# A change to a kernel

A Trainium2 kernel in Tile for eight cores. Each change is traced through the code before it is run; then its result is given, and at the end why.

## The inputs

From the reference program:

~~~python
kernel_name = 'mk_seq_postln_d1_jaxref_r4_91a93c'
~~~

The reference program's inputs, by name, type and shape, before any split over the cores:

~~~text
L0_attn_x: bfloat16 [16, 512, 256]
L0_attn_Wq: bfloat16 [256, 256]
L0_attn_Wk: bfloat16 [256, 256]
L0_attn_Wv: bfloat16 [256, 256]
L0_attn_gq: bfloat16 [16]
L0_attn_gk: bfloat16 [16]
L0_attn_Wo: bfloat16 [256, 256]
L0_attn_bo: bfloat16 [256]
L0_attn_ln_w: bfloat16 [256]
L0_attn_ln_b: bfloat16 [256]
L0_ffn_ln_gamma: bfloat16 [256]
L0_ffn_ln_beta: bfloat16 [256]
L0_ffn_mu: bfloat16 [256, 16, 16]
L0_ffn_scale: bfloat16 [1]
L0_ffn_w1: bfloat16 [16, 256, 64]
L0_ffn_b1: bfloat16 [16, 64]
L0_ffn_w2: bfloat16 [16, 64, 256]
L0_ffn_b2: bfloat16 [16, 256]
~~~

## The kernel

This version passes the check below.

~~~python
import contextlib
import numpy as np
import ml_dtypes
from concourse import mybir, bass
from concourse.libnrt import get_dma_mask_from_physical, PhysicalAddress, logical_to_physical_core_id
A = mybir.ActivationFunctionType
O = mybir.AluOpType
X = mybir.AxisListType.X
BF = mybir.dt.bfloat16
F32 = mybir.dt.float32
THRESH = 0.29514
SHARP = 15.0
EPS = 1e-5
def input_shard_spec():
    return {"L0_attn_x": (("core_a", "core_b", "hbm"), None, None)}
T_HI = float(np.float32(THRESH).astype(ml_dtypes.bfloat16))
T_LO = THRESH - T_HI
def _consts():
    p = np.arange(128)
    a = np.zeros((128, 262), np.float32)
    a[:, 0:128] = np.eye(128)
    a[:, 128:256] = (p[:, None] // 16 == p[None, :] // 16)
    for q in range(2):
        mine = (p // 16) % 2 == q
        a[:, 256 + q] = mine
        a[:, 258 + q] = ~mine & (p % 16 < 2)
        a[:, 260 + q] = np.where(mine, 0.0, np.where(p % 16 == 0, -T_HI, np.where(p % 16 == 1, -T_LO, 0.0)))
    b = np.zeros((128, 768), np.float32)
    s = np.arange(256)
    b[0:8, 0:256] = (p[0:8, None] == s[None, :] // 32)
    b[0:16, 256:512] = (p[0:16, None] == s[None, :] // 16)
    b[0:16, 512:640] = (p[0:16, None] == p[None, :] % 16)
    r = p
    head = 4 * ((r % 32) // 16) + r // 32
    b[:, 640:768] = (p[:, None] // 16 == head[None, :])
    return a.astype(ml_dtypes.bfloat16), b.astype(ml_dtypes.bfloat16)
class Counted:
    def __init__(self, eng):
        self.eng, self.cols = eng, 0
    def matmul(self, out, lhsT, rhs, **kw):
        self.cols += int(np.prod(rhs.shape[1:]))
        return self.eng.matmul(out, lhsT=lhsT, rhs=rhs, **kw)
    def transpose(self, out, in_, ident):
        self.cols += 128
        return self.eng.transpose(out, in_, ident)
def kernel(tc, ins, outs):
    nc = tc.nc
    I = {k.replace("L0_", ""): v for k, v in ins.items()}
    out = outs[0]
    x = I["attn_x"]
    V, S, G = nc.vector, nc.scalar, nc.gpsimd
    T = Counted(nc.tensor)
    ET_ = mybir.EngineType
    with contextlib.ExitStack() as es:
        cp = es.enter_context(tc.tile_pool(name="const", bufs=1))
        wk = es.enter_context(tc.tile_pool(name="work", bufs=2))
        ps = es.enter_context(tc.tile_pool(name="psum", bufs=1, space=bass.MemoryType.PSUM))
        es.enter_context(tc.manual_schedule(engines={ET_.Activation, ET_.PE}))
        banks = {"sc": [ps.tile([128, 1024], F32, name=f"sc{i}") for i in range(2)],
                 "av": [ps.tile([128, 512], F32, name=f"av{i}") for i in range(2)],
                 "mi": [ps.tile([128, 512], F32, name=f"mi{i}") for i in range(2)]}
        turn = {k: 0 for k in banks}
        def psum(kind, shape, dt):
            t = banks[kind][turn[kind] % 2]
            turn[kind] += 1
            n = int(np.prod(shape[1:]))
            ap = t[:] if dt == F32 else t[:].bitcast(dt)
            ap = ap[0:shape[0], 0:n]
            if len(shape) == 3:
                ap = ap.rearrange("p (a b) -> p a b", a=shape[1])
            elif len(shape) == 4:
                ap = ap.rearrange("p (a b c) -> p a b c", a=shape[1], b=shape[2])
            return ap
        def misc(shape, dt=F32):
            return psum("mi", shape, dt)
        def avt(shape, dt=F32):
            return psum("av", shape, dt)
        def big(shape, dt=F32):
            return psum("sc", shape, dt)
        ca, cb = _consts()
        ctab = nc.inline_tensor(ca)
        ctab2 = nc.inline_tensor(cb)
        xt = [cp.tile([128, 4, 256], BF, name=f"x{b}") for b in range(2)]
        xTt = [cp.tile([128, 2, 512], BF, name=f"xT{b}") for b in range(2)]
        xr = [x[b].rearrange("(c p) d -> p c d", p=128) for b in range(2)]
        ct = cp.tile([128, 262], BF, name="ct")
        cu = cp.tile([128, 768], BF, name="cu")
        wqk = cp.tile([128, 2, 512], BF, name="wqk")
        wv = cp.tile([128, 2, 256], BF, name="wv")
        wo = cp.tile([128, 2, 256], BF, name="wo")
        cols = cp.tile([128, 4], BF, name="cols")
        g16 = cp.tile([16, 2], BF, name="g16")
        nc.sync.dma_start(out=xt[0][:, 0:2, :], in_=xr[0][:, 0:2, :])
        S.dma_start(out=ct[:], in_=ctab[:, :])
        nc.sync.dma_start(out=wqk[:, :, 0:256], in_=I["attn_Wq"].rearrange("(k p) n -> p k n", p=128))
        S.dma_start(out=wqk[:, :, 256:512], in_=I["attn_Wk"].rearrange("(k p) n -> p k n", p=128))
        S.preload_act_table_set("natural_log_exp_and_others")
        with nc.allow_non_contiguous_dma(reason="small columns"):
            G.dma_start(out=cols[:, 0:2], in_=I["attn_ln_w"].rearrange("(k p) -> p k", p=128))
            G.dma_start(out=cols[:, 2:4], in_=I["attn_ln_b"].rearrange("(k p) -> p k", p=128))
            G.dma_start(out=g16[:, 0:1], in_=I["attn_gq"].rearrange("(p o) -> p o", o=1))
            G.dma_start(out=g16[:, 1:2], in_=I["attn_gk"].rearrange("(p o) -> p o", o=1))
        nc.sync.dma_start(out=xt[0][:, 2:4, :], in_=xr[0][:, 2:4, :])
        nc.sync.dma_start_transpose(out=xTt[0][:], in_=x[0])
        nc.sync.dma_start(out=wv[:], in_=I["attn_Wv"].rearrange("(k p) n -> p k n", p=128))
        nc.sync.dma_start(out=cu[:], in_=ctab2[:, :])
        nc.sync.dma_start(out=xt[1][:], in_=xr[1])
        nc.sync.dma_start_transpose(out=xTt[1][:], in_=x[1])
        wor = I["attn_Wo"].rearrange("(g q c d) n -> c q d g n", g=2, q=2, c=4, d=16)
        for c in range(4):
            for q in range(2):
                nc.sync.dma_start(out=wo[32 * c + 16 * q:32 * c + 16 * q + 16], in_=wor[c, q])
        rows = cp.tile([128, 3, 256], BF, name="rows")
        for i, k in enumerate(("attn_bo", "ffn_ln_gamma", "ffn_ln_beta")):
            nc.sync.dma_start(out=rows[:, i, :], in_=I[k].rearrange("(o d) -> o d", o=1).to_broadcast([128, 256]))
        scl = cp.tile([128, 1], BF, name="scl")
        nc.sync.dma_start(out=scl[:], in_=I["ffn_scale"].rearrange("(o d) -> o d", o=1).to_broadcast([128, 1]))
        mu = cp.tile([128, 2, 256], BF, name="mu")
        nc.sync.dma_start(out=mu[:], in_=I["ffn_mu"].rearrange("(k p) e s -> p k (e s)", p=128))
        w1 = cp.tile([128, 2, 16, 64], BF, name="w1")
        for k in range(2):
            nc.sync.dma_start(out=w1[:, k], in_=I["ffn_w1"].rearrange("e (k p) h -> k p e h", p=128)[k])
        w2 = cp.tile([128, 8, 256], BF, name="w2")
        nc.sync.dma_start(out=w2[:], in_=I["ffn_w2"].rearrange("(q two) h d -> (two h) q d", two=2))
        b1 = cp.tile([8, 128], BF, name="b1")
        nc.sync.dma_start(out=b1[:], in_=I["ffn_b1"].rearrange("(q two) h -> q (two h)", two=2))
        b2 = cp.tile([16, 256], BF, name="b2")
        nc.sync.dma_start(out=b2[:], in_=I["ffn_b2"][:, :])
        ident = ct[:, 0:128]
        bd = ct[:, 128:256]
        sel8 = cu[0:8, 0:256]
        sel16 = cu[0:16, 256:512]
        epst = cp.tile([128, 1], F32, name="epst")
        V.memset(epst[:], EPS)
        ones = cp.tile([128, 128], BF, name="ones")
        V.memset(ones[:], 1.0)
        mk = cp.tile([128, 6], F32, name="mk")
        V.tensor_copy(mk[:], ct[:, 256:262])
        colf = cp.tile([128, 4], F32, name="colf")
        mhalf = cp.tile([128, 8], F32, name="mhalf")
        G.memset(mhalf[:], -0.5)
        onesf = cp.tile([128, 128], F32, name="onesf")
        G.memset(onesf[:], 1.0)
        every, vpad, hbd = [], [], []
        U32 = mybir.dt.uint32
        I32 = mybir.dt.int32
        for b in range(2):
            vp = cp.tile([128, 4, 2, 256], BF, name=f"vpad{b}")
            G.memset(vp[:].bitcast(U32), 0)
            vpad.append(vp)
        for b in range(2):
            h_ = cp.tile([128, 8, 32], BF, name=f"hbd{b}")
            G.memset(h_[:].bitcast(U32), 0)
            hbd.append(h_)
        for b in range(2):
            every.append(cp.tile([128, 7, 1024], BF, name=f"every{b}"))
        qT = [[cp.tile([128, 2, 512], BF, name=f"qT{b}{p}") for p in range(2)] for b in range(2)]
        kT = [[cp.tile([128, 2, 512], BF, name=f"kT{b}{p}") for p in range(2)] for b in range(2)]
        gs = [cp.tile([128, 2, 512], BF, name=f"gs{b}") for b in range(2)]
        xb = [cp.tile([128, 4, 256], F32, name=f"xb{b}") for b in range(2)]
        gqm = [cp.tile([128, 128], BF, name=f"gqm{p}") for p in range(2)]
        gkm = [cp.tile([128, 8], BF, name=f"gkm{p}") for p in range(2)]
        mus = cp.tile([128, 2, 256], BF, name="mus")
        wvp = cp.tile([128, 2, 256], BF, name="wvp")
        for k in range(2):
            for g in range(2):
                G.tensor_copy(wvp[:, k, 128 * g:128 * g + 128].rearrange("p (c q d) -> p q c d", c=4, q=2),
                              wv[:, k, 128 * g:128 * g + 128].rearrange("p (q c d) -> p q c d", c=4, q=2))
        sclf = cp.tile([128, 1], F32, name="sclf")
        st = [dict() for _ in range(2)]
        def newton(dst, src, n, pool=False):
            y = dst
            t = wk.tile([128, n], F32, name=f"nt{n}")
            V.tensor_scalar(y.bitcast(I32), src.bitcast(I32), 1, None, O.arith_shift_right)
            V.tensor_scalar(y.bitcast(I32), y.bitcast(I32), -1, 0x5F3759DF, O.mult, O.add)
            for _ in range(3):
                if pool:
                    G.tensor_tensor(t[:], y, y, O.mult)
                    G.tensor_tensor(t[:], t[:], src, O.mult)
                    G.tensor_scalar(t[:], t[:], -0.5, 1.5, O.mult, O.add)
                    G.tensor_tensor(y, t[:], y, O.mult)
                else:
                    V.tensor_tensor(t[:], y, y, O.mult)
                    V.scalar_tensor_tensor(t[:], t[:], -0.5, src, O.mult, O.mult)
                    V.scalar_tensor_tensor(y, t[:], 1.5, y, O.add, O.mult)
        def h16(ap):
            return ap.rearrange("p (h d) -> p h d", d=16)
        def prologue0():
            stats = cp.tile([128, 4, 6], F32, name="stats0")
            mv = cp.tile([128, 4, 2], F32, name="mv0")
            lv = cp.tile([128, 4], F32, name="lv0")
            rs = cp.tile([128, 4], F32, name="rs0")
            xh = wk.tile([128, 4, 256], BF, name="xh0", tag="t_xh", bufs=1)
            xnT = wk.tile([128, 2, 512], BF, name="xnT0", tag="t_xnT", bufs=1)
            sq = wk.tile([128, 4, 512], F32, name="sq0", tag="t_sq", bufs=1)
            ss = cp.tile([128, 128], F32, name="ss0")
            rn = cp.tile([128, 128], F32, name="rn0")
            qkh = wk.tile([128, 4, 512], BF, name="qkh0", tag="t_qkh", bufs=1)
            pqs = []
            def lnorm(h):
                for c in (2 * h, 2 * h + 1):
                    V.bn_stats(stats[:, c, :], xt[0][:, c, :])
                    V.bn_aggr(mv[:, c, :], stats[:, c, :])
                s2 = slice(2 * h, 2 * h + 2)
                S.activation(lv[:, s2], mv[:, s2, 1], A.Ln, bias=epst[:])
                S.activation(rs[:, s2], lv[:, s2], A.Exp, scale=-0.5)
                if h == 0:
                    V.tensor_copy(colf[:], cols[:])
            def project(h):
                for c in (2 * h, 2 * h + 1):
                    V.tensor_scalar(xh[:, c, :], xt[0][:, c, :], mv[:, c, 0:1], rs[:, c:c + 1], O.subtract, O.mult)
                for k in range(2):
                    tn = misc([128, 256], BF)
                    for ci in range(2):
                        T.transpose(tn[:, ci * 128:(ci + 1) * 128], xh[:, 2 * h + ci, k * 128:(k + 1) * 128], ident)
                    dst = xnT[:, k, h * 256:(h + 1) * 256]
                    if k == 0:
                        V.tensor_scalar(dst, tn[:], colf[:, 0:1], colf[:, 2:3], O.mult, O.add)
                    else:
                        S.activation(dst, tn[:], A.Identity, scale=colf[:, 1:2], bias=colf[:, 3:4])
                for ci in range(2):
                    c = 2 * h + ci
                    pq = (avt if h == 0 else misc)([128, 512])
                    for k in range(2):
                        T.matmul(pq[:], lhsT=xnT[:, k, c * 128:(c + 1) * 128], rhs=wqk[:, k, :], start=k == 0, stop=k == 1)
                    S.activation(sq[:, c, :], pq[:], A.Square)
                    pqs.append(pq)
            def norm(h):
                for c in (2 * h, 2 * h + 1):
                    V.tensor_reduce(ss[:, c * 32:(c + 1) * 32], h16(sq[:, c, :]), X, O.add)
                sl = slice(64 * h, 64 * h + 64)
                V.tensor_scalar_max(ss[:, sl], ss[:, sl], 1e-24)
                if h == 0:
                    S.activation(rn[:, sl], ss[:, sl], A.Ln)
                    S.activation(rn[:, sl], rn[:, sl], A.Exp, scale=-0.5)
                    S.preload_act_table(A.Sigmoid)
                else:
                    newton(rn[:, sl], ss[:, sl], 64)
                for ci in range(2):
                    c = 2 * h + ci
                    V.tensor_tensor(h16(qkh[:, c, :]), h16(pqs[2 * h + ci][:]),
                                    rn[:, c * 32:(c + 1) * 32].unsqueeze(2).to_broadcast([128, 32, 16]), O.mult)
            def back(h):
                if h == 0:
                    tq, tk = big([128, 2, 256], BF), big([128, 2, 256], BF)
                else:
                    tq, tk = avt([128, 2, 256], BF), avt([128, 2, 256], BF)
                for g in range(2):
                    for ci in range(2):
                        T.transpose(tq[:, g, ci * 128:(ci + 1) * 128], qkh[:, 2 * h + ci, g * 128:(g + 1) * 128], ident)
                    for ci in range(2):
                        T.transpose(tk[:, g, ci * 128:(ci + 1) * 128], qkh[:, 2 * h + ci, 256 + g * 128:256 + (g + 1) * 128], ident)
                yield
                for g in range(2):
                    for p in range(2):
                        dk = kT[0][p][:, g, h * 256:(h + 1) * 256]
                        V.tensor_scalar(dk, tk[:, g, :], mk[:, p:p + 1], mk[:, 4 + p:5 + p], O.mult, O.add)
                    for p in range(2):
                        dq = qT[0][p][:, g, h * 256:(h + 1) * 256]
                        if h == 0:
                            S.activation(dq, tq[:, g, :], A.Identity, scale=mk[:, p:p + 1], bias=mk[:, 2 + p:3 + p])
                        else:
                            V.tensor_scalar(dq, tq[:, g, :], mk[:, p:p + 1], mk[:, 2 + p:3 + p], O.mult, O.add)
            return lnorm, project, norm, back
        def gate_consts():
            pg = avt([128, 2])
            T.matmul(pg[:], lhsT=cu[0:16, 512:640], rhs=g16[:], start=True, stop=True)
            gc = cp.tile([128, 2], F32, name="gc")
            V.tensor_copy(gc[:], pg[:])
            for p in range(2):
                gm = cp.tile([128, 2], F32, name=f"gm{p}")
                V.tensor_scalar(gm[:], gc[:], mk[:, p:p + 1], None, O.mult)
                V.tensor_scalar(gqm[p][:], cu[:, 640:768], gm[:, 0:1], None, O.mult)
                V.tensor_scalar(gkm[p][:], cu[:, 640:768].rearrange("p (h d) -> p h d", d=16)[:, :, 0], gm[:, 1:2], None, O.mult)
        def values(b):
            for c2 in range(2):
                pg = misc([128, 2, 2, 8])
                for c in range(2):
                    cc = c2 * 2 + c
                    for g in range(2):
                        for p in range(2):
                            T.matmul(pg[:, c, g, :], lhsT=kT[b][p][:, g, cc * 128:(cc + 1) * 128], rhs=gkm[p][:], start=p == 0, stop=p == 1)
                gk = wk.tile([128, 2, 16], F32, name="gk")
                V.tensor_copy(gk[:], pg.rearrange("p c g h -> p c (g h)"))
                pv = misc([128, 2, 256])
                for c in range(2):
                    cc = c2 * 2 + c
                    for k in range(2):
                        T.matmul(pv[:, c, :], lhsT=xTt[b][:, k, cc * 128:(cc + 1) * 128], rhs=wvp[:, k, :], start=k == 0, stop=k == 1)
                for q in range(2):
                    dst = vpad[b][:, c2 * 2:c2 * 2 + 2, q, :].rearrange("p c (h q d) -> p c h q d", q=2, d=16)[:, :, :, q, :]
                    sv = pv.rearrange("p c (h q d) -> p c h q d", q=2, d=16)[:, :, :, q, :]
                    sg = gk[:].rearrange("p c (h q) -> p c h q", q=2)[:, :, :, q].unsqueeze(3).to_broadcast([128, 2, 8, 16])
                    V.tensor_tensor(dst, sv, sg, O.mult)
                yield
        def gates(b):
            for g in range(2):
                pg = misc([128, 512])
                for p in range(2):
                    T.matmul(pg[:], lhsT=gqm[p][:], rhs=qT[b][p][:, g, :], start=p == 0, stop=p == 1)
                V.tensor_copy(gs[b][:, g, :], pg[:])
                yield
            for c in range(4):
                G.tensor_tensor(xb[b][:, c, :], xt[b][:, c, :], rows[:, 0, :], O.add)
        def prologue1():
            b = 1
            stats = cp.tile([128, 4, 6], F32, name="stats1")
            mv = cp.tile([128, 4, 2], F32, name="mv1")
            ve = cp.tile([128, 4], F32, name="ve1")
            rs = cp.tile([128, 4], F32, name="rs1")
            xh = wk.tile([128, 4, 256], BF, name="xh1", tag="t_xh", bufs=1)
            xhT = cp.tile([128, 4, 2, 128], BF, name="xhT1")
            xnT = wk.tile([128, 2, 512], BF, name="xnT1", tag="t_xnT", bufs=1)
            for c in range(4):
                V.bn_stats(stats[:, c, :], xt[b][:, c, :])
                V.bn_aggr(mv[:, c, :], stats[:, c, :])
            V.tensor_scalar(ve[:], mv[:, :, 1], EPS, None, O.add)
            G.tensor_tensor(rs[:], ve[:], mhalf[:, 0:4], O.pow)
            yield
            for c in range(4):
                V.tensor_scalar(xh[:, c, :], xt[b][:, c, :], mv[:, c, 0:1], rs[:, c:c + 1], O.subtract, O.mult)
            nc.sync.dma_start_transpose(out=xhT[:].rearrange("p c k t -> p (c k) t"), in_=xh[:].rearrange("p c d -> p (c d)"))
            yield
            for k in range(2):
                V.tensor_scalar(xnT[:, k, :].rearrange("p (c t) -> p c t", c=4), xhT[:, :, k, :], colf[:, k:k + 1], colf[:, 2 + k:3 + k], O.mult, O.add)
            ss = cp.tile([128, 128], F32, name="ss1")
            rn = cp.tile([128, 128], F32, name="rn1")
            qr = wk.tile([128, 4, 512], F32, name="qr1", tag="t_sq", bufs=1)
            qkh = wk.tile([128, 4, 512], BF, name="qkh1", tag="t_qkh", bufs=1)
            qkT = cp.tile([128, 4, 4, 128], BF, name="qkT1")
            for c in range(4):
                pq = misc([128, 512])
                for k in range(2):
                    T.matmul(pq[:], lhsT=xnT[:, k, c * 128:(c + 1) * 128], rhs=wqk[:, k, :], start=k == 0, stop=k == 1)
                V.tensor_copy(qr[:, c, :], pq[:])
                sq = wk.tile([128, 512], BF, name="sq1")
                G.tensor_tensor(sq[:], qr[:, c, :], qr[:, c, :], O.mult)
                V.tensor_reduce(ss[:, c * 32:(c + 1) * 32], h16(sq[:]), X, O.add)
                yield
            for h in range(2):
                hs = slice(64 * h, 64 * h + 64)
                V.tensor_scalar_max(ss[:, hs], ss[:, hs], 1e-24)
                newton(rn[:, hs], ss[:, hs], 64, True)
                for c in (2 * h, 2 * h + 1):
                    V.tensor_tensor(h16(qkh[:, c, :]), h16(qr[:, c, :]),
                                    rn[:, c * 32:(c + 1) * 32].unsqueeze(2).to_broadcast([128, 32, 16]), O.mult)
                cs = slice(2 * h, 2 * h + 2)
                nc.sync.dma_start_transpose(out=qkT[:, cs].rearrange("p c k t -> p (c k) t"), in_=qkh[:, cs, :].rearrange("p c d -> p (c d)"))
                for p in range(2):
                    for (dst, off, cc) in ((kT, 2, 4), (qT, 0, 2)):
                        eng = G if p == 0 else V
                        eng.tensor_scalar(dst[b][p][:, :, 256 * h:256 * h + 256].rearrange("p g (c t) -> p c g t", c=2), qkT[:, cs, off:off + 2, :], mk[:, p:p + 1], mk[:, cc + p:cc + p + 1], O.mult, O.add)
            yield
        avs = {}
        def scores(b, th, g, s, jp):
            t0 = th * 256
            sc = big([128, 2, 2, 256])
            for par in range(2):
                for jj in range(2):
                    j = jp * 2 + jj
                    T.matmul(sc[:, jj, par, :], lhsT=kT[b][par][32 * j:32 * j + 32, g, s * 128:(s + 1) * 128],
                             rhs=qT[b][par][32 * j:32 * j + 32, g, t0:t0 + 256], start=True, stop=True, tile_position=(32 * j, 0))
            rt = wk.tile([128, 2, 2, 256], BF, name="rt", tag="rt", bufs=14)
            S.activation(rt[:], sc[:], A.Sigmoid, scale=SHARP)
            return rt
        def gather(b, th, g, s, jp, rt):
            key = (b, th, g)
            if key not in avs:
                avs[key] = [avt([128, 512]), 0]
            av, n = avs[key]
            av = av[:, 0:256]
            for jj in range(2):
                for par in range(2):
                    c = 2 * jj + par
                    T.matmul(av[32 * c:32 * c + 32, :], lhsT=vpad[b][:, s, jp, g * 128 + 32 * c:g * 128 + 32 * c + 32],
                             rhs=rt[:, jj, par, :], start=n == 0, stop=n == 7, tile_position=(0, 32 * c))
            avs[key][1] = n + 1
            if n == 7:
                if g == 0:
                    st[b][f"coll{th}"] = cp.tile([128, 2, 256], BF, name=f"coll{b}{th}")
                V.tensor_tensor(st[b][f"coll{th}"][:, g, :], av[:], gs[b][:, g, th * 256:th * 256 + 256], O.mult)
        def post(b, th, tail=False):
            d = st[b]
            if th == 0:
                d["x1"] = cp.tile([128, 4, 256], F32, name=f"x1{b}")
                d["xn"] = cp.tile([128, 4, 256], BF, name=f"xn{b}")
                d["xuT"] = cp.tile([128, 2, 512], BF, name=f"xuT{b}")
            coll = d[f"coll{th}"]
            xu = wk.tile([128, 2, 256], BF, name="xu")
            for cc in range(2):
                c = th * 2 + cc
                py = misc([128, 256])
                for g in range(2):
                    T.matmul(py[:], lhsT=coll[:, g, cc * 128:(cc + 1) * 128], rhs=wo[:, g, :], start=g == 0, stop=g == 1)
                z = wk.tile([128, 256], F32, name="z")
                V.tensor_tensor(z[:], py[:], xb[b][:, c, :], O.add)
                stt = wk.tile([128, 6], F32, name="stt")
                mv = wk.tile([128, 2], F32, name="mvz")
                V.bn_stats(stt[:], z[:])
                V.bn_aggr(mv[:], stt[:])
                vv = wk.tile([128, 2], F32, name="vv")
                V.tensor_scalar(vv[:, 0:1], mv[:, 1:2], EPS, None, O.add)
                V.tensor_scalar(vv[:, 1:2], mv[:, 1:2], 1.0 + EPS, EPS * EPS, O.mult, O.add)
                rr = wk.tile([128, 2], F32, name="rr")
                G.tensor_tensor(rr[:], vv[:], mhalf[:, 0:2], O.pow)
                xg = wk.tile([128, 256], F32, name="xg")
                V.scalar_tensor_tensor(xg[:], z[:], mv[:, 0:1], rows[:, 1, :], O.subtract, O.mult)
                xn = d["xn"][:, c, :]
                V.scalar_tensor_tensor(xn, xg[:], rr[:, 1:2], rows[:, 2, :], O.mult, O.add)
                junk = wk.tile([128, 256], F32, name="junk")
                sq = wk.tile([128, 1], F32, name="sqs")
                if tail:
                    S.activation(junk[:], xn, A.Square, accum_out=sq[:])
                else:
                    V.scalar_tensor_tensor(junk[:], xn, 1.0, xn, O.mult, O.mult, accum_out=sq[:])
                V.tensor_scalar_max(sq[:], sq[:], 1e-24)
                rn = wk.tile([128, 1], F32, name="rn2")
                G.tensor_tensor(rn[:], sq[:], mhalf[:, 0:1], O.pow)
                V.tensor_scalar(xu[:, cc, :], xn, rn[:], None, O.mult)
                G.tensor_scalar(d["x1"][:, c, :], z[:], mv[:, 0:1], rr[:, 0:1], O.subtract, O.mult)
                yield
            d["xu"] = xu
        def post_t(b, th, dma=False):
            d = st[b]
            xu = d["xu"]
            if not dma:
                tp = misc([128, 2, 256], BF)
                for k in range(2):
                    for cc in range(2):
                        T.transpose(tp[:, k, cc * 128:(cc + 1) * 128], xu[:, cc, k * 128:(k + 1) * 128], ident)
                V.tensor_copy(d["xuT"][:, :, th * 256:th * 256 + 256], tp[:])
            else:
                for cc in range(2):
                    c = th * 2 + cc
                    nc.sync.dma_start_transpose(out=d["xuT"][:, :, c * 128:(c + 1) * 128], in_=xu[:, cc, :])
        def prep_mu():
            V.tensor_copy(sclf[:], scl[:])
            m2 = wk.tile([128, 2, 256], BF, name="m2")
            G.tensor_tensor(m2[:], mu[:], mu[:], O.mult)
            pn = misc([128, 2])
            for sh in range(2):
                for k in range(2):
                    T.matmul(pn[:, sh:sh + 1], lhsT=m2[:, k, sh * 128:(sh + 1) * 128], rhs=ones[:, 0:1], start=k == 0, stop=k == 1)
            nm = wk.tile([128, 2], F32, name="nm")
            V.tensor_scalar_max(nm[:], pn[:], 1e-24)
            rm = wk.tile([128, 2], F32, name="rm")
            G.tensor_tensor(rm[:], nm[:], mhalf[:, 0:2], O.pow)
            V.tensor_scalar(rm[:], rm[:], sclf[:], None, O.mult)
            yield
            dg = wk.tile([128, 2, 128], F32, name="dgm")
            pr = misc([128, 256])
            for sh in range(2):
                V.tensor_scalar(dg[:, sh, :], ident, rm[:, sh:sh + 1], None, O.mult)
                T.matmul(pr[:, sh * 128:(sh + 1) * 128], lhsT=onesf[:], rhs=dg[:, sh, :], start=True, stop=True)
            for k in range(2):
                V.tensor_tensor(mus[:, k, :], mu[:, k, :], pr[:], O.mult)
            for q in range(8):
                G.tensor_scalar(w2[:, q, :], w2[:, q, :], 0.5, None, O.mult)
            yield
        def logT(dst, b, sh, stop=True):
            for k in range(2):
                T.matmul(dst, lhsT=mus[:, k, sh * 128:(sh + 1) * 128], rhs=st[b]["xuT"][:, k, :], start=k == 0, stop=stop and k == 1)
        def ffn_a(b, tail=False):
            d = st[b]
            xuT = d["xuT"]
            nr = wk.tile([128, 4], F32, name="nr")
            d["dr"] = dr = wk.tile([128, 4, 128], BF, name="dr")
            d["ncx"] = ncx = wk.tile([128, 2], F32, name="ncx")
            if tail:
                d["LT"] = LT = big([128, 2, 512])
                for sh in range(2):
                    logT(LT[:, sh, :], b, sh)
                V.tensor_reduce(ncx[:], LT[:], X, O.max, negate=True)
            else:
                for sh in range(2):
                    LT = misc([128, 512])
                    logT(LT[:], b, sh)
                    V.tensor_reduce(ncx[:, sh:sh + 1], LT[:], X, O.max, negate=True)
                    yield
            for c2 in range(2):
                L = misc([128, 2, 256])
                for c in range(2):
                    for k in range(2):
                        T.matmul(L[:, c, :], lhsT=xuT[:, k, (c2 * 2 + c) * 128:(c2 * 2 + c + 1) * 128], rhs=mus[:, k, :], start=k == 0, stop=k == 1)
                V.tensor_reduce(nr[:, c2 * 2:c2 * 2 + 2], L[:], X, O.max, negate=True)
                for c in range(2):
                    V.tensor_scalar(dr[:, c2 * 2 + c, :], ident, nr[:, c2 * 2 + c:c2 * 2 + c + 1], None, O.mult)
                yield
        def exp_mm(b, tail=False):
            d = st[b]
            if tail:
                LT = [d["LT"][:, 0, :], d["LT"][:, 1, :]]
            else:
                LT = []
                for sh in range(2):
                    t = misc([128, 512])
                    logT(t[:], b, sh)
                    LT.append(t[:])
            L2 = big([128, 2, 512])
            for sh in range(2):
                logT(L2[:, sh, :], b, sh, stop=False)
                T.matmul(L2[:, sh, :], lhsT=ones[:], rhs=d["dr"][:].rearrange("p c n -> p (c n)"), start=False, stop=True)
            d["LTs"], d["L2"] = LT, L2
        def exps(b):
            d = st[b]
            LT, L2 = d["LTs"], d["L2"]
            d["ET"] = wk.tile([128, 2, 512], BF, name="ET", bufs=1)
            d["CT"] = wk.tile([128, 2, 512], BF, name="CT", bufs=1)
            d["den"] = wk.tile([128, 2], F32, name="den")
            S.preload_act_table(A.Exp)
            for sh in range(2):
                S.activation(d["ET"][:, sh, :], LT[sh], A.Exp, bias=d["ncx"][:, sh:sh + 1], accum_out=d["den"][:, sh:sh + 1])
            S.activation(d["CT"][:], L2[:], A.Exp)
            S.preload_act_table(A.Sigmoid)
        def ffn_b(b, tail=False):
            d = st[b]
            ET, CT, den, xn = d["ET"], d["CT"], d["den"], d["xn"]
            rd = wk.tile([128, 2], F32, name="rd")
            E = wk.tile([128, 2, 4, 128], BF, name="E", bufs=1)
            V.reciprocal(rd[:], den[:])
            for sh in range(2):
                V.tensor_scalar(ET[:, sh, :], ET[:, sh, :], rd[:, sh:sh + 1], None, O.mult)
                if tail:
                    te = misc([128, 4, 128], BF)
                    for c in range(4):
                        T.transpose(te[:, c, :], ET[:, sh, c * 128:(c + 1) * 128], ident)
                    if sh == 0:
                        V.tensor_copy(E[:, sh], te[:])
                    else:
                        S.copy(E[:, sh], te[:])
            if not tail:
                nc.sync.dma_start_transpose(out=E[:].rearrange("p a c t -> p (a c) t"), in_=ET[:].rearrange("p a n -> p (a n)"))
            yield
            sT = wk.tile([128, 2, 256], BF, name="sT")
            for k in range(2):
                pst = misc([128, 256])
                for c in range(4):
                    T.matmul(pst[:].rearrange("p (a s) -> p a s", a=2), lhsT=xn[:, c, k * 128:(k + 1) * 128], rhs=E[:, :, c, :], start=c == 0, stop=c == 3)
                if tail and k == 1:
                    S.copy(sT[:, k, :], pst[:])
                else:
                    V.tensor_copy(sT[:, k, :], pst[:])
            yield
            hp = misc([128, 8, 32])
            T.matmul(hp[:].rearrange("p a b -> p (a b)"), lhsT=b1[:], rhs=sel8, start=True, stop=False, skip_group_check=True)
            for q in range(8):
                for k in range(2):
                    T.matmul(hp[:, q, :], lhsT=w1[:, k, 2 * q:2 * q + 2, :].rearrange("p a b -> p (a b)"), rhs=sT[:, k, 32 * q:32 * q + 32], start=False, stop=k == 1, skip_group_check=True)
            d["hp"] = hp
            cs = misc([128, 4])
            for c in range(4):
                for sh in range(2):
                    T.matmul(cs[:, c:c + 1], lhsT=CT[:, sh, c * 128:(c + 1) * 128], rhs=ones[:, 0:1], start=sh == 0, stop=sh == 1)
            d["rc"] = wk.tile([128, 4], F32, name="rc")
            V.reciprocal(d["rc"][:], cs[:])
            yield
        def erf(b):
            d = st[b]
            d["er"] = wk.tile([128, 8, 32], F32, name="er")
            S.activation(d["er"][:], d["hp"][:], A.Erf, scale=float(1.0 / np.sqrt(2.0)))
        def ffn_c(b, tail=False):
            d = st[b]
            er, hp, CT, rc, x1 = d["er"], d["hp"], d["CT"], d["rc"], d["x1"]
            for i in range(2):
                V.scalar_tensor_tensor(hbd[b][64 * i:64 * i + 64, :, 16 * i:16 * i + 16], er[64 * i:64 * i + 64, :, 16 * i:16 * i + 16], 1.0,
                                       hp[64 * i:64 * i + 64, :, 16 * i:16 * i + 16], O.add, O.mult)
            so = misc([128, 2, 256])
            for sh in range(2):
                T.matmul(so[:, sh, :], lhsT=sel16[:, sh * 128:(sh + 1) * 128], rhs=b2[:], start=sh == 0, stop=False, skip_group_check=True)
            for q in range(8):
                r = 32 * (q % 4)
                T.matmul(so[r:r + 32, q // 4, :], lhsT=hbd[b][:, q, :], rhs=w2[:, q, :], start=False, stop=True, skip_group_check=True, tile_position=(0, r))
            sos = wk.tile([128, 2, 256], BF, name="sos")
            V.tensor_copy(sos[:], so[:])
            yield
            d["fin"] = fin = cp.tile([128, 4, 256], BF, name=f"fin{b}")
            for c in range(4):
                po = avt([128, 256]) if tail and c % 2 else misc([128, 256])
                for sh in range(2):
                    T.matmul(po[:], lhsT=CT[:, sh, c * 128:(c + 1) * 128], rhs=sos[:, sh, :], start=sh == 0, stop=sh == 1)
                z = wk.tile([128, 256], F32, name="z2")
                V.scalar_tensor_tensor(z[:], po[:], rc[:, c:c + 1], x1[:, c, :], O.mult, O.add)
                stt = wk.tile([128, 6], F32, name="stt2")
                mv = wk.tile([128, 2], F32, name="mvz2")
                V.bn_stats(stt[:], z[:])
                V.bn_aggr(mv[:], stt[:])
                vv = wk.tile([128, 1], F32, name="vv2")
                V.tensor_scalar(vv[:], mv[:, 1:2], EPS, None, O.add)
                rr = wk.tile([128, 1], F32, name="rr2")
                G.tensor_tensor(rr[:], vv[:], mhalf[:, 0:1], O.pow)
                V.tensor_scalar(fin[:, c, :], z[:], mv[:, 0:1], rr[:], O.subtract, O.mult)
                yield
        def send(cc_, b, slot, c0, c1):
            fin = st[b]["fin"]
            for arm in tc.SwitchCoreId([ET_.Pool], n=128):
                r = arm.logical % 8
                if r == 0:
                    if slot == 0:
                        cc_.wait_entry_barrier(synchronizes=[every[b][:]])
                    cc_.wait_inc(cc_.sems[slot], 80, acquire=[every[b][:, :, c0 * 256:c1 * 256]])
                    continue
                dst = PhysicalAddress.from_phys(logical_to_physical_core_id(arm.logical - r))
                m = get_dma_mask_from_physical(int(arm) % 128, dst.phys)
                cc_.remote_dma(every[b][:, r - 1, c0 * 256:c1 * 256], fin[:, c0:c1, :].rearrange("p c d -> p (c d)"),
                               remote_sem=cc_.sems[slot], pid=dst.pnc, routing_id=dst.rid, dma_engine_mask=m)
        def store(b, c0, c1):
            fin = st[b]["fin"]
            nc.sync.dma_start(out=out[b].rearrange("(c p) d -> p c d", p=128)[:, c0:c1, :], in_=fin[:, c0:c1, :])
            for r in range(1, 8):
                nc.sync.dma_start(out=out[2 * r + b].rearrange("(c p) d -> p c d", p=128)[:, c0:c1, :],
                                  in_=every[b][:, r - 1, c0 * 256:c1 * 256].rearrange("p (c d) -> p c d", d=256))
        def run(gen):
            for _ in gen:
                pass
        warm = cp.tile([128, 512], BF, name="warm")
        V.memset(warm[:].bitcast(U32), 0)
        wp = big([128, 2, 512])
        for i in range(9):
            T.matmul(wp[:, i % 2, :], lhsT=warm[:, 0:128], rhs=warm[:], start=True, stop=True)
        lnorm, project, norm, back = prologue0()
        lnorm(0)
        lnorm(1)
        project(0)
        project(1)
        order = []
        for b in range(2):
            order += [(b, 0, g, s, jp) for g in range(2) for s in range(2) for jp in range(2)]
            order += [(b, 0, g, s, jp) for g in range(2) for s in range(2, 4) for jp in range(2)]
            order += [(b, 1, g, s, jp) for g in range(2) for s in range(4) for jp in range(2)]
        rts, done = {}, [0]
        def sc_(i):
            if i < 64:
                rts[i] = scores(*order[i])
        def av_(hi):
            while done[0] < min(hi, 64):
                gather(*order[done[0]], rts.pop(done[0]))
                done[0] += 1
        def nothing():
            pass
        def nx(gen):
            next(gen, None)
        def spin(n, dst=None):
            for _ in range(n):
                nc.tensor.matmul(dst, lhsT=warm[:, 0:128], rhs=warm[:, 0:256], start=False, stop=True, skip_group_check=True)
        for i in range(14):
            T.matmul(wp[:, i % 2, :], lhsT=warm[:, 0:128], rhs=warm[:], start=True, stop=True)
        norm(0)
        b0 = back(0)
        nx(b0)
        nx(b0)
        sc_(0)
        norm(1)
        plan = {}
        def at(slot, fn, *args):
            plan.setdefault(slot, []).append((fn, args))
        p1, v0, v1, ga0, ga1, pm = prologue1(), values(0), values(1), gates(0), gates(1), prep_mu()
        bk = back(1)
        po = {(b, th): post(b, th, (b, th) == (1, 1)) for b in range(2) for th in range(2)}
        fa = [ffn_a(0), ffn_a(1, True)]
        fb = [ffn_b(0), ffn_b(1, True)]
        fc = [ffn_c(0), ffn_c(1, True)]
        at(0, gate_consts)
        at(2, nx, bk)
        at(2, nx, bk)
        at(7, nx, v0)
        at(9, nx, v0)
        at(11, nx, ga0)
        at(12, nx, ga0)
        at(12, nx, ga0)
        at(8, nx, p1)
        at(8, nx, p1)
        for i in (13, 14, 15, 16, 17):
            at(i, nx, p1)
        at(18, nx, pm)
        at(20, nx, pm)
        at(21, nx, po[0, 0])
        at(22, nx, po[0, 0])
        at(22, nx, po[0, 0])
        at(23, post_t, 0, 0, True)
        at(28, nx, v1)
        at(30, nx, v1)
        for i in (31, 32, 32):
            at(i, nx, ga1)
        at(35, nx, po[0, 1])
        at(36, nx, po[0, 1])
        at(36, nx, po[0, 1])
        at(42, post_t, 0, 1)
        for i in (43, 44, 45, 46, 46):
            at(i, nx, fa[0])
        at(48, exp_mm, 0)
        at(48, exps, 0)
        at(48, nx, fb[0])
        at(52, nx, po[1, 0])
        at(53, nx, po[1, 0])
        at(53, nx, po[1, 0])
        at(54, post_t, 1, 0, True)
        at(55, nx, fb[0])
        at(57, nx, fb[0])
        at(58, erf, 0)
        at(60, nx, fc[0])
        for i in (62, 63, 63, 63):
            at(i, nx, fc[0])
        for i in range(64):
            early = []
            for fn, args in early:
                fn(*args)
            sc_(i + 1)
            if i == 8:
                for b in range(2):
                    G.memset(every[b][:].bitcast(U32), 0)
            T.cols = 0
            for fn, args in plan.get(i, []):
                fn(*args)
            if i >= 10 and i % 2 == 0:
                av_(min(i, 2 * (i - 9)))
            key = order[done[0] - 1][:3] if done[0] else None
            if key and avs[key][1] < 8 and T.cols < 400:
                spin(2 if T.cols < 200 else 1, avs[key][0][:, 256:512])
            elif i < 6:
                spin(3, banks["av"][1][:, 256:512])
        with tc.collective(replica_groups=[list(range(8))], shared_outs=[every[0][:]], sems=1) as cc_:
            send(cc_, 0, 0, 0, 4)
        store(0, 0, 4)
        av_(64)
        run(po[1, 1])
        post_t(1, 1)
        run(fa[1])
        exp_mm(1, True)
        exps(1)
        run(fb[1])
        erf(1)
        run(fc[1])
        with tc.collective(replica_groups=[list(range(8))], shared_outs=[every[1][:]], sems=2, stream="late") as cc_:
            send(cc_, 1, 0, 0, 2)
            send(cc_, 1, 1, 2, 4)
        store(1, 0, 2)
        store(1, 2, 4)
~~~

## The check

Each version is built for the chip and then run in the instruction-level simulator with its race detector on. The run must end, and the outputs must be finite and agree with the reference within bounds. A version can fail by a data race, a semaphore race, a deadlock, NaN or inf, wrong values, a read of memory that it has not written, or a refusal by the build. The simulator fills memory that was never written with NaN and refuses most reads of bytes that still belong to an earlier tile. Tile gives a tile its slot at its first write; tiles of one tag take their slots in the order in which the code first writes them, while other ready work may be reordered; a deadlock over slots is found when the kernel is built.

## Change 1, to the kernel above

~~~diff
--- before.py
+++ after.py
@@ -28,7 +28,7 @@
     b = np.zeros((128, 768), np.float32)
     s = np.arange(256)
     b[0:8, 0:256] = (p[0:8, None] == s[None, :] // 32)
-    b[0:16, 256:512] = (p[0:16, None] == s[None, :] // 16)
+    b[0:16, 256:512] = 2.0 * (p[0:16, None] == s[None, :] // 16)
     b[0:16, 512:640] = (p[0:16, None] == p[None, :] % 16)
     r = p
     head = 4 * ((r % 32) // 16) + r // 32
@@ -126,6 +126,11 @@
         nc.sync.dma_start(out=b1[:], in_=I["ffn_b1"].rearrange("(q two) h -> q (two h)", two=2))
         b2 = cp.tile([16, 256], BF, name="b2")
         nc.sync.dma_start(out=b2[:], in_=I["ffn_b2"][:, :])
+        ztab = nc.inline_tensor(np.zeros((128, 1024), ml_dtypes.bfloat16))
+        every = [cp.tile([128, 7, 1024], BF, name=f"every{b}") for b in range(2)]
+        for b in range(2):
+            for r in range(7):
+                nc.sync.dma_start(out=every[b][:, r, :], in_=ztab[:, :])
         ident = ct[:, 0:128]
         bd = ct[:, 128:256]
         sel8 = cu[0:8, 0:256]
@@ -141,7 +146,7 @@
         G.memset(mhalf[:], -0.5)
         onesf = cp.tile([128, 128], F32, name="onesf")
         G.memset(onesf[:], 1.0)
-        every, vpad, hbd = [], [], []
+        vpad, hbd = [], []
         U32 = mybir.dt.uint32
         I32 = mybir.dt.int32
         for b in range(2):
@@ -152,8 +157,6 @@
             h_ = cp.tile([128, 8, 32], BF, name=f"hbd{b}")
             G.memset(h_[:].bitcast(U32), 0)
             hbd.append(h_)
-        for b in range(2):
-            every.append(cp.tile([128, 7, 1024], BF, name=f"every{b}"))
         qT = [[cp.tile([128, 2, 512], BF, name=f"qT{b}{p}") for p in range(2)] for b in range(2)]
         kT = [[cp.tile([128, 2, 512], BF, name=f"kT{b}{p}") for p in range(2)] for b in range(2)]
         gs = [cp.tile([128, 2, 512], BF, name=f"gs{b}") for b in range(2)]
@@ -318,11 +321,11 @@
             G.tensor_tensor(rs[:], ve[:], mhalf[:, 0:4], O.pow)
             yield
             for c in range(4):
-                V.tensor_scalar(xh[:, c, :], xt[b][:, c, :], mv[:, c, 0:1], rs[:, c:c + 1], O.subtract, O.mult)
+                G.tensor_scalar(xh[:, c, :], xt[b][:, c, :], mv[:, c, 0:1], rs[:, c:c + 1], O.subtract, O.mult)
             nc.sync.dma_start_transpose(out=xhT[:].rearrange("p c k t -> p (c k) t"), in_=xh[:].rearrange("p c d -> p (c d)"))
             yield
             for k in range(2):
-                V.tensor_scalar(xnT[:, k, :].rearrange("p (c t) -> p c t", c=4), xhT[:, :, k, :], colf[:, k:k + 1], colf[:, 2 + k:3 + k], O.mult, O.add)
+                G.tensor_scalar(xnT[:, k, :].rearrange("p (c t) -> p c t", c=4), xhT[:, :, k, :], colf[:, k:k + 1], colf[:, 2 + k:3 + k], O.mult, O.add)
             ss = cp.tile([128, 128], F32, name="ss1")
             rn = cp.tile([128, 128], F32, name="rn1")
             qr = wk.tile([128, 4, 512], F32, name="qr1", tag="t_sq", bufs=1)
@@ -454,8 +457,6 @@
                 T.matmul(pr[:, sh * 128:(sh + 1) * 128], lhsT=onesf[:], rhs=dg[:, sh, :], start=True, stop=True)
             for k in range(2):
                 V.tensor_tensor(mus[:, k, :], mu[:, k, :], pr[:], O.mult)
-            for q in range(8):
-                G.tensor_scalar(w2[:, q, :], w2[:, q, :], 0.5, None, O.mult)
             yield
         def logT(dst, b, sh, stop=True):
             for k in range(2):
@@ -571,7 +572,7 @@
                 r = 32 * (q % 4)
                 T.matmul(so[r:r + 32, q // 4, :], lhsT=hbd[b][:, q, :], rhs=w2[:, q, :], start=False, stop=True, skip_group_check=True, tile_position=(0, r))
             sos = wk.tile([128, 2, 256], BF, name="sos")
-            V.tensor_copy(sos[:], so[:])
+            V.tensor_scalar(sos[:], so[:], 0.5, None, O.mult)
             yield
             d["fin"] = fin = cp.tile([128, 4, 256], BF, name=f"fin{b}")
             for c in range(4):
@@ -612,6 +613,8 @@
         def run(gen):
             for _ in gen:
                 pass
+        def nx(gen):
+            next(gen, None)
         warm = cp.tile([128, 512], BF, name="warm")
         V.memset(warm[:].bitcast(U32), 0)
         wp = big([128, 2, 512])
@@ -637,12 +640,13 @@
                 done[0] += 1
         def nothing():
             pass
-        def nx(gen):
-            next(gen, None)
         def spin(n, dst=None):
             for _ in range(n):
                 nc.tensor.matmul(dst, lhsT=warm[:, 0:128], rhs=warm[:, 0:256], start=False, stop=True, skip_group_check=True)
-        for i in range(14):
+        p1 = prologue1()
+        nx(p1)
+        nx(p1)
+        for i in range(20):
             T.matmul(wp[:, i % 2, :], lhsT=warm[:, 0:128], rhs=warm[:], start=True, stop=True)
         norm(0)
         b0 = back(0)
@@ -653,70 +657,65 @@
         plan = {}
         def at(slot, fn, *args):
             plan.setdefault(slot, []).append((fn, args))
-        p1, v0, v1, ga0, ga1, pm = prologue1(), values(0), values(1), gates(0), gates(1), prep_mu()
+        v0, v1, ga0, ga1, pm = values(0), values(1), gates(0), gates(1), prep_mu()
         bk = back(1)
         po = {(b, th): post(b, th, (b, th) == (1, 1)) for b in range(2) for th in range(2)}
         fa = [ffn_a(0), ffn_a(1, True)]
         fb = [ffn_b(0), ffn_b(1, True)]
         fc = [ffn_c(0), ffn_c(1, True)]
         at(0, gate_consts)
-        at(2, nx, bk)
-        at(2, nx, bk)
-        at(7, nx, v0)
-        at(9, nx, v0)
-        at(11, nx, ga0)
-        at(12, nx, ga0)
-        at(12, nx, ga0)
-        at(8, nx, p1)
-        at(8, nx, p1)
-        for i in (13, 14, 15, 16, 17):
+        at(5, nx, bk)
+        at(5, nx, bk)
+        for i in (8, 9, 10, 11, 12):
             at(i, nx, p1)
-        at(18, nx, pm)
-        at(20, nx, pm)
+        at(12, nx, v0)
+        at(13, nx, v0)
+        at(14, nx, ga0)
+        at(15, nx, ga0)
+        at(15, nx, ga0)
+        at(17, nx, pm)
+        at(19, nx, pm)
+        at(20, nx, po[0, 0])
         at(21, nx, po[0, 0])
-        at(22, nx, po[0, 0])
-        at(22, nx, po[0, 0])
-        at(23, post_t, 0, 0, True)
+        at(21, nx, po[0, 0])
+        at(22, post_t, 0, 0, True)
+        at(27, nx, v1)
         at(28, nx, v1)
-        at(30, nx, v1)
-        for i in (31, 32, 32):
+        for i in (29, 30, 30):
             at(i, nx, ga1)
         at(35, nx, po[0, 1])
         at(36, nx, po[0, 1])
         at(36, nx, po[0, 1])
-        at(42, post_t, 0, 1)
+        at(41, post_t, 0, 1)
         for i in (43, 44, 45, 46, 46):
             at(i, nx, fa[0])
         at(48, exp_mm, 0)
         at(48, exps, 0)
         at(48, nx, fb[0])
+        at(51, nx, po[1, 0])
         at(52, nx, po[1, 0])
-        at(53, nx, po[1, 0])
-        at(53, nx, po[1, 0])
-        at(54, post_t, 1, 0, True)
-        at(55, nx, fb[0])
-        at(57, nx, fb[0])
-        at(58, erf, 0)
-        at(60, nx, fc[0])
-        for i in (62, 63, 63, 63):
+        at(52, nx, po[1, 0])
+        at(53, post_t, 1, 0, True)
+        at(54, nx, fb[0])
+        at(56, nx, fb[0])
+        at(57, erf, 0)
+        at(59, nx, fc[0])
+        for i in (61, 62, 63, 63):
             at(i, nx, fc[0])
         for i in range(64):
             early = []
             for fn, args in early:
                 fn(*args)
             sc_(i + 1)
-            if i == 8:
-                for b in range(2):
-                    G.memset(every[b][:].bitcast(U32), 0)
             T.cols = 0
             for fn, args in plan.get(i, []):
                 fn(*args)
-            if i >= 10 and i % 2 == 0:
-                av_(min(i, 2 * (i - 9)))
+            if i >= 14 and i % 2 == 0:
+                av_(min(i, 2 * (i - 12)))
             key = order[done[0] - 1][:3] if done[0] else None
-            if key and avs[key][1] < 8 and T.cols < 400:
-                spin(2 if T.cols < 200 else 1, avs[key][0][:, 256:512])
-            elif i < 6:
+            if key and avs[key][1] < 8 and T.cols < 500:
+                spin(2 if T.cols < 250 else 1, avs[key][0][:, 256:512])
+            elif i < 5:
                 spin(3, banks["av"][1][:, 256:512])
         with tc.collective(replica_groups=[list(range(8))], shared_outs=[every[0][:]], sems=1) as cc_:
             send(cc_, 0, 0, 0, 4)
~~~

### Trace

1. Hunks in order.
 - `_consts`: `b[0:16, 256:512]` doubled (the `sel16` table).
 - `ztab` is new and `every` moves up; 14 sync DMAs zero `every[b][:, r, :]`.
 - The `every` list and its later allocation go.
 - `prologue1`: `xh1` and `xnT1` arithmetic moves from V to G.
 - `prep_mu`: halving of `w2` removed.
 - `ffn_c`: `sos` becomes 0.5 times `so`.
 - `nx` defined earlier; two `nx(p1)` before the second warm loop, which grows from 14 to 20.
 - The slot plan is shifted; the `every` memsets go.
 - Gathers start at 14 with limit `2 * (i - 12)`; spin thresholds change.

2. Scaling. `so` was `b2` spread by `sel16`, plus `hbd` times half of `w2`. Now it is 2·b2 plus `hbd` times full `w2`, and `sos` takes half of that. The value 2.0 is exact in bf16. Rows 512:640 of `cu` are untouched, so `gate_consts` sees the same table. V reads PSUM as the one tensor input of `tensor_scalar`, and writes bf16 to SBUF. The arithmetic is unchanged.

3. `every`. Per b, seven DMAs write [128, 1024] from a [128, 1024] bf16 table, which covers all 7 rows. The tiles are the same two of 14336 bytes per partition, so space does not grow. They are written long before `shared_outs=[every[0][:]]`, and Tile tracks the local DMA writes against the collective's use of that tile. The memsets removed from slot 8 are replaced by these writes.

4. `prologue1` on G. `xh1` reads `xt[1]`, `mv1` and `rs1`; `rs1` comes from G's `O.pow` with `mhalf`, already set. `colf` is written in `lnorm(0)`, before `nx(p1)`. All operands are SBUF, so GpSimd's lack of a PSUM port is not involved. `xh1` shares tag `t_xh`, one slot, with `xh0`; the last readers of `xh0` are the transposes in `project(1)`, traced earlier. The seven yields of p1 are spent as two up front and five at slots 8 to 12. At slot 8 `xnT1` and `qr1` follow the last reads of `xnT0` and `sq0`. At slot 12 `qkh1` follows `back(1)` at slot 5. Those tags close.

5. Early order. `back(1)` at slot 5 writes `kT[0]` for s = 2, 3. The first score with s = 2 is `order[8]`, issued by `sc_(8)` at i = 7. `v0` at 12 and 13 fills `vpad[0]`, and `ga0` at 14 and 15 fills `gs[0]`, before the first gather that uses each. These producers come first.

6. Does the later gather start exhaust `rt` with `bufs=14`? Scores 0 to 13 take 14 slots by i = 12. Score 14 at i = 13 needs slot 0, freed by gather 0 at i = 14. PE first issues score 15's matmuls; its `sc` bank is the one of score 13, whose Sigmoid precedes Sigmoid 14 and does not wait. PE then reaches gathers 0 to 3 (`av_(4)`), which free slots for Sigmoids 14 to 17. Between score 14's matmuls and these gathers on PE are also a step of `v0` and one of `ga0`, which need no activation behind Sigmoid 14. This is a stall, with no cycle visible.

7. Gather counts against `post`. The limit gives `done` = 4 at i = 14, 8 at 16, min(18, 12) = 12 at 18, 16 at 20, 20 at 22, 24 at 24. In `order` for (0, 0), gathers 0–3 are g = 0 with s 0–1, 4–7 are g = 1 with s 0–1, 8–11 are g = 0 with s 2–3, and 12–15 are g = 1 with s 2–3. So `n == 7` is met for g = 0 at gather 11, and for g = 1 at gather 15.

8. Is `coll0` complete when `post(0, 0)` first runs? The plan now has `at(20, nx, po[0, 0])`. In the loop body `for fn, args in plan.get(i, [])` precedes `av_(...)`. At i = 19, an odd trip, there is no gather. At i = 20 `post` therefore runs with `done` = 12. The tile `coll00` exists, created at gather 11, and only `[:, 0, :]` has been written. `T.matmul(py[:], lhsT=coll[:, g, cc * 128:(cc + 1) * 128], ...)` at g = 1, cc = 0 reads `coll[:, 1, 0:128]`, which no traced instruction has written.

9. Can scheduling rescue it? PE is under `manual_schedule`, so this matmul stands ahead of gathers 12 to 15 on PE. The V write of `coll[:, 1, :]` is traced afterwards and becomes a write that must follow the read. No dependency can run the other way. In the former schedule `post` came at 21 after `av_(20)` at i = 20, so all 16 gathers were done.

10. What lies in those bytes? `coll00` is a fresh named tile in the `bufs=1` pool `cp`; no earlier tile of that name exists, so the bytes are never-written memory, which holds NaN. From there NaN would reach `py`, `z`, and the layer norm of chunk 0.

11. Remaining slots. `po[0, 1]` at 35 follows `av_(34)`, which covers gather 31. `po[1, 0]` at 51 follows `av_(50)`, which covers gather 47. `v1` at 27 and 28 follows p1's end at 12. `fc[0]` gets five steps at 59, 61, 62, 63, 63, which fills `fin`. These hold.

12. Weighing. One fault is certain on every schedule: the read of `coll0[:, 1, :]` before its first write. The forecast is a read of unwritten memory; the same event could be reported through the NaN it carries, which is the nearest alternative letter.

Verdict before the run: it reads memory that it has not written, or goes out of bounds (chance of passing: 3 in 100).

### Result

The version read memory that it had not written, or went out of bounds.

~~~text
concourse.bass_interp.WorkerFailure: Worker process crashed during simulation: 1 (exit code 1), 2 (exit code 1), 3 (exit code 1), 4 (exit code 1), 5 (exit code 1), 6 (exit code 1), 7 (exit code 1), 8 (exit code 1)
Worker 1 raised RuntimeError: Attempt to read data for sbuf tensor coll00_711 (id: 113) accessed memory that's uninitialized
(The other workers' errors are in this exception's `raised`, and on stderr.)
~~~

## Trying a fix

Step 8 found this fault, and the message's tensor `coll00` is its tile: the `g == 1` half, unwritten with `done` = 12. `at(20, nx, po[0, 0])` set it off. The repair must place `post(0, 0)` behind gather 15; slot 21 follows the `av_(16)` of slot 20.

~~~diff
--- before.py
+++ after.py
@@ -676,5 +676,5 @@
         at(17, nx, pm)
         at(19, nx, pm)
-        at(20, nx, po[0, 0])
+        at(21, nx, po[0, 0])
         at(21, nx, po[0, 0])
         at(21, nx, po[0, 0])
~~~

At i = 20 the loop calls `av_(16)`, so gathers 11 and 15 have written both halves of `coll00` before three steps run at slot 21; `post_t` at 22 still follows `xu`. The `misc` banks keep their order, and the gather limits stay. The other `post` slots have all their gathers. Remaining risk lies in what the crash hid: the 14-slot `rt` ring and the zeroing DMAs of `every` before remote writes. Both look ordered. Chance of passing: 88 in 100.

The patched version passed the check.

The run confirms that one plan line was enough for the simulator's check; the patched version was not run on a chip. The patch cures the fault: all 16 gathers of (0, 0) now precede `post(0, 0)`. It gives up only the early first step at slot 20. Another place to mend is the gather limit, raised so that `done` is 16 after i = 18 (not run). No run tested the other hunks alone. The try counted the `rt` ring among what the crash hid, but a deadlock over slots is found when the kernel is built, and change 1 had already been built and reached the simulation.

## Why change 1 failed

The rule is that a consumer traced before its producer gets no dependency on it: Tile orders the later write after the earlier read. It comes from the code's trace order and the simulator's refusal. Before the change, slot 21 ran after `av_(20)` of the trip before, which protected both halves.

On a chip the matmul would also take whatever the SBUF bytes held, so results would be wrong (not run).

The trace in hindsight. In step 2, "Rows 512:640 of `cu`" names columns, as in `cu[0:16, 512:640]`; nothing rests on it. Steps 7, 8 and 9 decided the case and hold. The message confirms the buffer but not which half. Step 10's path of NaN into `py` was not run, since the simulator stopped at the read. The patched version keeps the other hunks of change 1 and the gather limit. Its pass bears out, for the simulator only, the closures of steps 2 to 5, step 6's finding of no deadlock over `rt`, and the remaining slots of step 11.

To carry over. When slots of a hand-made issue plan are shifted together with a gather limit, recompute how many gathers are done at each consumer's slot, counting that the plan's calls run before the same trip's gathers.
